# A change to a kernel

A Trainium2 kernel in Tile for eight cores. Each change is traced through the code before it is run; then its result is given, and at the end why.

## The inputs

From the reference program:

~~~python
kernel_name = 'mk_decoder_preln_d1_seqx_r8_6a9439'
~~~

The reference program's inputs, by name, type and shape, before any split over the cores:

~~~text
x: bfloat16 [4, 256, 128]
ctx_1024: bfloat16 [4, 64, 128]
L0_attn_w_qkv: bfloat16 [128, 384]
L0_attn_ln_w: bfloat16 [128]
L0_attn_w_proj: bfloat16 [128, 128]
L0_xattn_ln_gamma: bfloat16 [128]
L0_xattn_ln_beta: bfloat16 [128]
L0_xattn_w_q: bfloat16 [128, 1024]
L0_xattn_w_kv: bfloat16 [128, 2048]
L0_xattn_w_out: bfloat16 [1024, 128]
L0_xattn_b_out: bfloat16 [128]
L0_xattn_gate: bfloat16 [1]
L0_ffn_router_w: bfloat16 [16, 128]
L0_ffn_bias: bfloat16 [16]
L0_ffn_gate_w: bfloat16 [16, 128, 128]
L0_ffn_up_w: bfloat16 [16, 128, 128]
L0_ffn_down_w: bfloat16 [16, 128, 128]
L0_ffn_sh_gate_w: bfloat16 [128, 256]
L0_ffn_sh_up_w: bfloat16 [128, 256]
L0_ffn_sh_down_w: bfloat16 [256, 128]
~~~

## The kernel

This version passes the check below.

~~~python
import ml_dtypes
import numpy as np
import concourse.bass as bass
import concourse.tile as tile
from concourse import mybir
DP = ("core_a", "core_b", "hbm")
F32 = mybir.dt.float32
F32R = mybir.dt.float32r
F16 = mybir.dt.float16
BF = mybir.dt.bfloat16
I32 = mybir.dt.int32
ALU = mybir.AluOpType
ACT = mybir.ActivationFunctionType
AX = mybir.AxisListType
def input_shard_spec():
    return {
        "x": (("core_a", "core_b"), "hbm", None),
        "ctx_1024": (("core_a", "core_b"), None, None),
    }
def _consts():
    p = np.arange(128)
    mask_t = np.where((p[:, None] % 32) > np.arange(32)[None, :], -1e30, 0.0)
    mask_s = np.where(np.arange(32)[None, :] > (p[:, None] % 32), -1e30, 0.0)
    ones_bd = (p[:, None] // 32 == (np.arange(128)[None, :] // 8) % 4).astype(np.float64)
    blk2 = (p[:, None] // 64 == np.arange(2)[None, :]).astype(np.float64)
    c = np.concatenate([mask_t, mask_s, ones_bd, blk2], axis=1)
    return np.ascontiguousarray(c.astype(ml_dtypes.bfloat16))
def kernel(tc: tile.TileContext, ins: dict, outs: list) -> None:
    nc = tc.nc
    sp = nc.sync
    P = 128
    cst = nc.inline_tensor(_consts(), name="kconsts")
    low = nc.inline_tensor(
        np.ascontiguousarray(np.broadcast_to(np.r_[-2.0 - np.arange(16) * 2.0**-19, 3e38], (128, 17)).astype(np.float32)), name="klow"
    )
    with tc.sbuf_pool(name="sb", bufs=1) as sb, tc.psum_pool(name="ps", bufs=1) as ps:
        def st(shape, dt, name):
            return sb.tile(list(shape), dt, name=name)
        def bank(i, shape, dt, name):
            return ps.tile(list(shape), dt, name=name, tag="b%d" % i)
        mine = st([P, 128], BF, "mine")
        every = st([P, 8, 128], BF, "every")
        ET = mybir.EngineType
        with tc.manual_schedule(engines={ET.PE, ET.DVE, ET.Activation, ET.Pool, ET.SP}):
            _body(tc, nc, ins, st, bank, cst, low, mine)
        with tc.collective(replica_groups=[list(range(8))], shared_outs=[every[:]], sems=1) as cc:
            (recv,) = cc.sems
            cc.remote_dma_broadcast_einops(every[:], mine[:], remote_sem=recv, repeat="R (q i) f -> S (R q) i f", sizes={"i": 8})
            cc.wait_inc(recv, 16, acquire=[every[:]])
        sp.dma_start(out=outs[0][:, :, :].flatten_outer_dims().rearrange("(p i) f -> p i f", i=8), in_=every[:])
def _body(tc, nc, ins, st, bank, cst, low, mine):
    P = 128
    pe, act, dve, pool, sp = nc.tensor, nc.scalar, nc.vector, nc.gpsimd, nc.sync
    x_sb = st([P, 128], BF, "x_sb")
    wqkv = st([P, 384], BF, "wqkv")
    ctx = st([64, 128], BF, "ctx")
    cs_t = st([P, 194], BF, "cs_t")
    lnw = st([P, 128], BF, "lnw")
    wkv = st([P, 2048], BF, "wkv")
    wq2 = st([P, 1024], BF, "wq2")
    wp = st([P, 128], BF, "wp")
    wo2 = st([P, 8, 128], BF, "wo2")
    gb = st([P, 2], BF, "gb")
    gate = st([P, 1], BF, "gate")
    bo = st([P, 1], BF, "bo")
    rw = st([16, 128], BF, "rw")
    rbias = st([P, 16], BF, "rbias")
    masked = st([P, 17], F32, "masked")
    gw = st([P, 18, 128], BF, "gw")
    uw = st([P, 18, 128], BF, "uw")
    dw = st([P, 18, 128], BF, "dw")
    sp.dma_start(out=x_sb[:], in_=ins["x"][:, :, :].flatten_outer_dims())
    act.dma_start(out=wqkv[:], in_=ins["L0_attn_w_qkv"][:, :])
    sp.dma_start(out=ctx[:], in_=ins["ctx_1024"][:, :, :].flatten_outer_dims())
    act.dma_start(out=lnw[:], in_=ins["L0_attn_ln_w"][:].unsqueeze(0).broadcast_to([P, 128]))
    sp.dma_start(out=cs_t[:], in_=cst[:, :])
    sp.dma_start(out=wkv[:], in_=ins["L0_xattn_w_kv"][:, :])
    sp.dma_start(out=wq2[:], in_=ins["L0_xattn_w_q"][:, :])
    sp.dma_start(out=wp[:], in_=ins["L0_attn_w_proj"][:, :])
    sp.dma_start(out=wo2[:], in_=ins["L0_xattn_w_out"][:, :].rearrange("(j p) n -> p j n", p=128))
    sp.dma_start(out=gw[:, 16:18, :], in_=ins["L0_ffn_sh_gate_w"][:, :].rearrange("d (s f) -> d s f", s=2))
    sp.dma_start(out=uw[:, 16:18, :], in_=ins["L0_ffn_sh_up_w"][:, :].rearrange("d (s f) -> d s f", s=2))
    sp.dma_start(out=gw[:, 0:16, :], in_=ins["L0_ffn_gate_w"][:, :, :].rearrange("e d f -> d e f"))
    sp.dma_start(out=uw[:, 0:16, :], in_=ins["L0_ffn_up_w"][:, :, :].rearrange("e d f -> d e f"))
    sp.dma_start(out=dw[:, 16:18, :], in_=ins["L0_ffn_sh_down_w"][:, :].rearrange("(s f) d -> f s d", s=2))
    sp.dma_start(out=dw[:, 0:16, :], in_=ins["L0_ffn_down_w"][:, :, :].rearrange("e f d -> f e d"))
    ident_t = st([P, 128], BF, "ident")
    id16_t = st([P, 128], F16, "id16")
    onesf = st([P, 128], BF, "onesf")
    kh = st([P, 4, 136], F16, "kh")
    kl = st([P, 4, 136], F16, "kl")
    vh = st([P, 128], F16, "vh")
    sel = st([P, 4, 4, 32], F16, "sel")
    qh = st([P, 4, 160], F16, "qh")
    ql = st([P, 4, 160], F16, "ql")
    dve.memset(onesf[:], 1.0)
    pool.affine_select(
        out=ident_t[:], in_=onesf[:], pattern=[[-1, 128]], compare_op=ALU.is_equal, fill=0.0, base=0, channel_multiplier=1
    )
    pool.tensor_copy(id16_t[:], ident_t[:])
    ident, id16, ones = ident_t[:], id16_t[:], onesf[:]
    c5 = st([P, 4], F32, "c5")
    dve.memset(c5[:, 1:2], 1e-10)
    dve.memset(c5[:, 2:3], -0.5)
    for t in (kh, qh, kl, ql):
        dve.memset(t[:].rearrange("p a x -> p (a x)").bitcast(F32), 0.0)
    dve.tensor_copy(sel[:], id16_t[:].rearrange("p (g k) -> p g k", k=32).unsqueeze(2).broadcast_to([P, 4, 4, 32]))
    pool.dma_start(out=rw[:], in_=ins["L0_ffn_router_w"][:, :])
    pool.dma_start(out=gate[:], in_=ins["L0_xattn_gate"][:].unsqueeze(0).broadcast_to([P, 1]))
    pool.dma_start(out=gb[:, 0:1], in_=ins["L0_xattn_ln_gamma"][:].unsqueeze(1))
    pool.dma_start(out=gb[:, 1:2], in_=ins["L0_xattn_ln_beta"][:].unsqueeze(1))
    w2 = st([P, 128], F32, "w2")
    pool.tensor_tensor(out=w2[:], in0=lnw[:], in1=lnw[:], op=ALU.mult)
    pool.dma_start(out=rbias[:], in_=ins["L0_ffn_bias"][:].unsqueeze(0).broadcast_to([P, 16]))
    mask_t = cs_t[:, 0:32]
    mask_s = cs_t[:, 32:64]
    ones_bd = cs_t[:, 64:192]
    blk2 = cs_t[:, 192:194]
    act.preload_act_table_set("natural_log_exp_and_others")
    def kview(t):
        return t[:, :, 0:128].rearrange("p a (r e) -> p a r e", e=32)[:, :, :, 0:8]
    def qview(t):
        return t[:, :, 0:32]
    def kflat(t, a):
        return t[:].rearrange("p a x -> p (a x)")[:, a * 128:(a + 1) * 128]
    fill_rhs = ones.unsqueeze(1).broadcast_to([P, 2, 128])
    wcount = [0]
    def warm(n, b, m=128):
        t = bank(b, [P, 256], F32, "warm%d" % wcount[0])
        wcount[0] += 1
        for k in range(n):
            pe.matmul(t[0:m, :], ones[:, 0:m], fill_rhs, start=True, stop=True)
    warm(8, 7)
    xT_ps = bank(0, [P, 128], BF, "xT_ps")
    pe.transpose(xT_ps[:], x_sb[:], ident)
    xT = st([P, 128], BF, "xT")
    dve.tensor_copy(xT[:], xT_ps[:])
    warm(1, 7)
    cs_ps, csb, qkv = {}, {}, {}
    for c, o, cb, qb in (("k", 128, 2, 1), ("q", 0, 4, 5), ("v", 256, 6, 0)):
        cs_t2 = bank(cb, [P, 128], F32, "cs_" + c)
        qkv_t = bank(qb, [P, 128], F32, "qkv_" + c)
        cs_ps[c], qkv[c] = cs_t2, qkv_t
        pe.matmul(cs_t2[:], ones, wqkv[:, o:o + 128], start=True, stop=True)
        pe.matmul(qkv_t[:], xT[:], wqkv[:, o:o + 128], start=True, stop=True)
        csb[c] = st([P, 128], F32, "csb_" + c)
        act.copy(csb[c][:], cs_t2[:])
    cT_ps = bank(2, [P, 64], BF, "cT_ps")
    pe.transpose(cT_ps[:], ctx[:], ident[0:64, 0:64])
    cT = st([P, 64], BF, "cT")
    ST = [bank(3, [P, 256], F32, "STa"), bank(7, [P, 256], F32, "STb")]
    for t in ST:
        pe.matmul(t[:], ident, mask_t.unsqueeze(1).broadcast_to([P, 8, 32]), start=True, stop=False)
    warm(4, 4)
    stt = st([P, 6], F32, "stt")
    mv = st([P, 2], F32, "mv")
    nmu = st([P, 1], F32, "nmu")
    epsp = st([P, 1], F32, "epsp")
    kc = st([P, 128], F32, "kc")
    qc = st([P, 128], F32, "qc")
    vc = st([P, 128], F32, "vc")
    ss = st([P, 2], F32, "ss")
    ssq = st([P, 1], F32, "ssq")
    junk = st([P, 2, 128], F32, "junk")
    dve.bn_stats(stt[:], x_sb[:])
    dve.bn_aggr(mv[:], stt[:])
    dve.tensor_scalar(out=nmu[:], in0=mv[:, 0:1], scalar1=-1.0, scalar2=None, op0=ALU.mult)
    dve.tensor_scalar(out=epsp[:], in0=mv[:, 1:2], scalar1=1e-5, scalar2=1e-6, op0=ALU.add, op1=ALU.mult)
    dve.tensor_scalar(out=ss[:, 1:2], in0=mv[:, 1:2], scalar1=1e-5, scalar2=128.0 * (1.0 - 1e-6), op0=ALU.add, op1=ALU.mult)
    def center(dst, c):
        dve.scalar_tensor_tensor(out=dst[:], in0=csb[c][:], scalar=nmu[:], in1=qkv[c][:], op0=ALU.mult, op1=ALU.add)
    lnk = st([P, 2], F32, "lnk")
    lnq = st([P, 1], F32, "lnq")
    rk = st([P, 2], F32, "rk")
    rq = st([P, 1], F32, "rq")
    center(kc, "k")
    act.activation(out=junk[:, 1, :], in_=kc[:], func=ACT.Square, accum_out=ss[:, 0:1])
    center(qc, "q")
    dve.scalar_tensor_tensor(out=junk[:, 0, :], in0=qc[:], scalar=1.0, in1=qc[:], op0=ALU.mult, op1=ALU.mult, accum_out=ssq[:])
    act.activation(out=lnk[:], in_=ss[:], func=ACT.Ln, bias=epsp[:], scale=1.0 / 128)
    act.activation(out=lnq[:], in_=ssq[:], func=ACT.Ln, bias=epsp[:], scale=1.0 / 128)
    act.activation(out=rk[:], in_=lnk[:], func=ACT.Exp, scale=-0.5)
    act.activation(out=rq[:], in_=lnq[:], func=ACT.Exp, scale=-0.5)
    kw = st([P, 128], F32, "kw")
    center(vc, "v")
    dve.scalar_tensor_tensor(out=kw[:], in0=kc[:], scalar=float(8.0**-0.5), in1=w2[:], op0=ALU.mult, op1=ALU.mult)
    kr = "p (r a d) -> p a r d"
    qr = "p (r e) -> p r e"
    kw_v = kw[:].rearrange(kr, r=4, a=4)
    dve.tensor_scalar(out=kview(kh), in0=kw_v, scalar1=rk[:, 0:1], scalar2=None, op0=ALU.mult)
    act.activation(out=qview(qh), in_=qc[:].rearrange(qr, r=4), func=ACT.Copy, scale=rq[:])
    act.activation(out=vh[:], in_=vc[:], func=ACT.Copy, scale=rk[:, 1:2])
    kn = st([P, 128], F32, "kn")
    qn = st([P, 128], F32, "qn")
    dve.tensor_scalar(out=kn[:], in0=kw[:], scalar1=rk[:, 0:1], scalar2=None, op0=ALU.mult)
    dve.tensor_copy(cT[:], cT_ps[:])
    dve.tensor_tensor(out=kview(kl), in0=kn[:].rearrange(kr, r=4, a=4), in1=kview(kh), op=ALU.subtract)
    pool.tensor_scalar(out=qn[:], in0=qc[:], scalar1=rq[:], scalar2=None, op0=ALU.mult)
    pool.tensor_tensor(out=qview(ql), in0=qn[:].rearrange(qr, r=4), in1=qview(qh), op=ALU.subtract)
    pool.dma_start(out=bo[:], in_=ins["L0_xattn_b_out"][:].unsqueeze(1))
    pool.dma_start(out=masked[:], in_=low[:, :])
    def gv(t):
        return t[:].rearrange("p g (a k) -> p a g k", k=32)
    def pv(t, o):
        return t[:, o:o + 4, :].rearrange("p a (g k) -> p a g k", k=32)
    S = [bank(1, [P, 256], F32, "Sa"), None]
    thk_ps = bank(0, [P, 4, 128], F16, "thk_ps")
    tlk_ps = bank(2, [P, 4, 128], F16, "tlk_ps")
    kTh = st([P, 4, 128], F16, "kTh")
    qTh = st([P, 4, 128], F16, "qTh")
    kTl = st([P, 4, 128], F16, "kTl")
    qTl = st([P, 4, 128], F16, "qTl")
    mask_s8 = mask_s.unsqueeze(1).broadcast_to([P, 8, 32])
    pe.matmul(S[0][:], ident, mask_s8, start=True, stop=False)
    warm(1, 6)
    thq_ps = bank(4, [P, 4, 128], F16, "thq_ps")
    def transpose4(dst, src):
        for a in range(4):
            pe.transpose(dst[:, a, :], kflat(src, a), id16)
    transpose4(thk_ps, kh)
    transpose4(thq_ps, qh)
    transpose4(tlk_ps, kl)
    k2_ps = bank(5, [P, 8, 64], F32, "k2_ps")
    def k2_mm(lo, hi):
        for j in range(lo, hi):
            pe.matmul(k2_ps[:, j, :], wkv[:, 128 * j:128 * j + 128], cT[:], start=True, stop=True)
    k2_mm(0, 4)
    tlq_ps = bank(6, [P, 4, 128], F16, "tlq_ps")
    transpose4(tlq_ps, ql)
    k2_mm(4, 8)
    k2 = st([P, 8, 64], F16, "k2")
    v2 = st([P, 8, 64], F16, "v2")
    tg = st([P, 2], F32, "tg")
    bt = st([P, 1], F16, "bt")
    wsum = st([P, 1], F32, "wsum")
    wpc = st([P, 128], F16, "wpc")
    dve.tensor_copy(gv(kTh), pv(thk_ps, 0))
    dve.tensor_copy(gv(qTh), pv(thq_ps, 0))
    act.activation(out=tg[:, 0:1], in_=gate[:], func=ACT.Exp, scale=2.0)
    act.copy(gv(kTl), pv(tlk_ps, 0))
    dve.tensor_copy(gv(qTl), pv(tlq_ps, 0))
    act.activation(out=k2[:], in_=k2_ps[:], func=ACT.Copy, scale=0.125)
    act.activation(out=junk[:, 0, :], in_=wp[:], func=ACT.Copy, scale=-1.0 / 128, accum_out=wsum[:])
    S[1] = bank(0, [P, 256], F32, "Sb")
    pe.matmul(S[1][:], ident, mask_s8, start=True, stop=False)
    def gcols(g):
        return slice(128 * (g % 2), 128 * (g % 2) + 128)
    for g in range(4):
        pe.matmul(S[g // 2][:, gcols(g)], qTh[:, g, :], kTh[:, g, :], start=False, stop=(g % 2 == 1))
    for kt, qt in ((kTh, qTh), (kTl, qTh), (kTh, qTl)):
        for g in range(4):
            pe.matmul(ST[g // 2][:, gcols(g)], kt[:, g, :], qt[:, g, :], start=False, stop=False)
    nm = [st([P, 8], BF, "nm%d" % i) for i in range(2)]
    PT = [st([P, 2, 128], F16, "PT%d" % i) for i in range(2)]
    for i in range(2):
        dve.tensor_reduce(nm[i][:], S[i][:].rearrange("p (g k) -> p g k", k=32), axis=AX.X, op=ALU.max, negate=True)
        for g in range(2):
            for a in range(4):
                pe.matmul(
                    ST[i][32 * a:32 * a + 32, gcols(g)],
                    nm[i][:, 4 * g + a:4 * g + a + 1].broadcast_to([P, 32]),
                    ident,
                    start=False,
                    stop=(g == 1),
                )
        act.activation(out=PT[i][:].rearrange("p g c -> p (g c)"), in_=ST[i][:], func=ACT.Exp)
    act.activation(out=wpc[:], in_=wp[:], func=ACT.Identity, bias=wsum[:])
    vbh = st([P, 4, 128], F16, "vbh")
    vbh_ps = bank(4, [P, 4, 128], F32, "vbh_ps")
    for g in range(4):
        pe.matmul(vbh_ps[:, g, :], sel[:, g, :, :].rearrange("p a k -> p (a k)"), vh[:], start=True, stop=True)
    wqT_ps = bank(1, [P, 4, 128], BF, "wqT_ps")
    wqT2_ps = bank(6, [P, 4, 128], BF, "wqT2_ps")
    for j in range(4):
        pe.transpose(wqT_ps[:, j, :], wq2[:, 128 * j:128 * j + 128], ident)
    wqT = st([P, 8, 128], BF, "wqT")
    dve.tensor_scalar(out=tg[:, 0:1], in0=tg[:, 0:1], scalar1=1.0, scalar2=None, op0=ALU.add)
    dve.reciprocal(tg[:, 1:2], tg[:, 0:1])
    dve.tensor_scalar(out=tg[:, 0:1], in0=tg[:, 1:2], scalar1=-2.0, scalar2=1.0, op0=ALU.mult, op1=ALU.add)
    dve.tensor_tensor(out=vbh[:], in0=vbh_ps[:], in1=ones_bd.unsqueeze(1).broadcast_to([P, 4, 128]), op=ALU.mult)
    dve.tensor_copy(wqT[:, 0:4, :], wqT_ps[:])
    L_ps = bank(2, [P, 128], F32, "L_ps")
    for i in range(2):
        for r in range(4):
            pe.matmul(
                L_ps[32 * r:32 * r + 32, 64 * i:64 * i + 64],
                ones_bd[:, 32 * r:32 * r + 32],
                PT[i][:, :, 32 * r:32 * r + 32],
                start=True,
                stop=True,
            )
    x1t = bank(5, [P, 128], F32, "x1")
    x1 = x1t[:]
    pe.matmul(x1, ident, x_sb[:], start=True, stop=False, skip_group_check=True)
    rL = st([P, 128], F32, "rL")
    lnL = st([P, 128], F32, "lnL")
    act.activation(out=lnL[:], in_=L_ps[:], func=ACT.Ln)
    act.activation(out=rL[:], in_=lnL[:], func=ACT.Exp, scale=-1.0)
    for j in range(4):
        pe.transpose(wqT2_ps[:, j, :], wq2[:, 512 + 128 * j:640 + 128 * j], ident)
    yT = bank(3, [P, 128], F32, "yT")
    for g in range(4):
        for r in range(4):
            o = yT[32 * r:32 * r + 32, 32 * g:32 * g + 32]
            pe.matmul(o, vbh[:, g, 32 * r:32 * r + 32], PT[g // 2][:, g % 2, 32 * r:32 * r + 32], start=True, stop=True)
    v2_ps = bank(7, [P, 8, 64], F32, "v2_ps")
    idr = st([P, 128], F32R, "idr")
    pool.tensor_copy(idr[:], ident)
    cm = st([P, 128], BF, "cm")
    pool.tensor_scalar(out=cm[:], in0=ident, scalar1=-1.0 / 128, scalar2=None, op0=ALU.add)
    gbf = st([P, 2], F32, "gbf")
    pool.tensor_copy(gbf[:], gb[:])
    beta = st([P, 1], F16, "beta")
    pool.tensor_copy(beta[:], gb[:, 1:2])
    gs = st([P, 8], F32, "gs")
    pool.memset(gs[:, 4:8], -3e38)
    th1 = st([P, 17], F32, "th1")
    pool.memset(th1[:, 16:17], 2e-20)
    yn = st([P, 128], F16, "yn")
    dve.tensor_tensor(out=yn[:], in0=yT[:], in1=rL[:], op=ALU.mult)
    dve.tensor_copy(wqT[:, 4:8, :], wqT2_ps[:])
    G = st([P, 2, 512], F16, "G")
    U = st([P, 2, 4, 128], F16, "U")
    gps = [bank(2, [P, 8, 64], F32, "gp0"), bank(0, [P, 8, 64], F32, "gp1")]
    def g_mm(hf):
        for j in range(4 * hf, 4 * hf + 4):
            for par in range(2):
                pe.matmul(
                    gps[par][:, j, :], wqT[64 * par:64 * par + 64, j, :], k2[64 * par:64 * par + 64, j, :], start=True, stop=True
                )
    g_mm(0)
    for j in range(8):
        pe.matmul(v2_ps[:, j, :], wkv[:, 1024 + 128 * j:1024 + 128 * j + 128], cT[:], start=True, stop=True)
    act.copy(v2[:], v2_ps[:])
    pe.matmul(x1, yn[:], wp[:], start=False, stop=True, skip_group_check=True)
    x1T_t = bank(3, [P, 128], F32, "x1T")
    x1T = x1T_t[:]
    pe.matmul(x1T, cm[:], xT[:], start=True, stop=False, skip_group_check=True)
    pe.matmul(x1T, wpc[:], yn[:], start=False, stop=True, skip_group_check=True)
    xg = st([P, 128], F32, "xg")
    rwT_ps = bank(4, [P, 16], BF, "rwT_ps")
    pe.transpose(rwT_ps[:], rw[:], ident[0:16, 0:16])
    rwT = st([P, 16], BF, "rwT")
    g_mm(1)
    seen = st([P, 8], F32, "seen")
    touched = [0]
    def touch(src):
        i = touched[0]
        touched[0] += 1
        dve.tensor_copy(seen[:, i:i + 1], src)
    def layer_stats(src, tag):
        s6 = st([P, 6], F32, "s6" + tag)
        m2 = st([P, 2], F32, "m2" + tag)
        dve.bn_stats(s6[:], src)
        dve.bn_aggr(m2[:], s6[:])
        return m2
    ups = [bank(6, [P, 4, 128], F32, "up0"), bank(7, [P, 4, 128], F32, "up1")]
    for par in range(2):
        for j in range(8):
            h2 = j % 2
            pe.matmul(
                ups[par][64 * h2:64 * h2 + 64, j // 2, :],
                v2[64 * par:64 * par + 64, j, :],
                wo2[64 * par:64 * par + 64, j, :],
                start=True,
                stop=True,
            )
    mv2 = layer_stats(x1, "b")
    dve.tensor_copy(G[:, 0, :], gps[0][:].rearrange("p j k -> p (j k)"))
    ln2 = st([P, 1], F32, "ln2")
    rstd2 = st([P, 1], F16, "rstd2")
    act.activation(out=ln2[:], in_=mv2[:, 1:2], func=ACT.Ln, bias=c5[:, 1:2], scale=1.0 + 1e-5)
    act.activation(out=rwT[:], in_=rwT_ps[:], func=ACT.Copy, scale=0.5)
    act.activation(out=rstd2[:], in_=ln2[:], func=ACT.Exp, scale=-0.5)
    act.activation(out=xg[:], in_=x1T, func=ACT.Copy, scale=gbf[:, 0:1])
    act.copy(G[:, 1, :], gps[1][:].rearrange("p j k -> p (j k)"))
    rB2 = bank(4, [P, 128], F32, "rB2")
    pe.matmul(rB2[:], rstd2[:].broadcast_to([P, 128]), id16, start=True, stop=True)
    xnT = st([P, 128], F16, "xnT")
    touch(xg[:, 0:1])
    dve.tensor_tensor(out=xnT[:], in0=rB2[:], in1=xg[:], op=ALU.mult)
    xnB = st([P, 128], F16, "xnB")
    act.activation(out=xnB[:], in_=xnT[:], func=ACT.Identity, bias=gbf[:, 1:2])
    act.activation(out=U[:, 0, :, :], in_=ups[0][:], func=ACT.Copy, scale=tg[:, 0:1])
    dve.tensor_scalar(out=U[:, 1, :, :], in0=ups[1][:], scalar1=tg[:, 0:1], scalar2=None, op0=ALU.mult)
    S2 = [bank(1, [P, 512], F32, "S2a"), None]
    STA = bank(2, [P, 4, 128], F32, "STA")
    ST2 = [STA[:, 0:2, :], STA[:, 2:4, :], None, None]
    def st2_mm(q, rhs, first):
        for k in range(2):
            o = 256 * (q % 2) + 128 * k
            pe.matmul(ST2[q][:, k, :], G[:, q // 2, o:o + 128], rhs, start=first and q == 0 and k == 0, stop=False)
    def st2_mm64(q, rhs, first):
        for k in range(2):
            for h2 in range(2):
                o = 256 * (q % 2) + 128 * k + 64 * h2
                pe.matmul(
                    ST2[q][64 * h2:64 * h2 + 64, k, :], G[:, q // 2, o:o + 64], rhs, start=first and k == 0, stop=False
                )
    beta_b = beta[:].broadcast_to([P, 128])
    pe.matmul(S2[0][:], beta_b, G[:, 0, :], start=True, stop=False)
    st2_mm(0, beta_b, True)
    st2_mm(1, beta_b, True)
    pe.matmul(S2[0][:], xnT[:], G[:, 0, :], start=False, stop=True)
    st2_mm(0, xnT[:], False)
    st2_mm(1, xnT[:], False)
    S2[1] = bank(4, [P, 512], F32, "S2b")
    pe.matmul(S2[1][:], xnB[:], G[:, 1, :], start=True, stop=True)
    rs_ps = bank(0, [P, 16], F32, "rs_ps")
    pe.matmul(rs_ps[:], ones, rwT[:], start=True, stop=True)
    nrs = st([P, 16], F32, "nrs")
    act.activation(out=nrs[:], in_=rs_ps[:], func=ACT.Copy, scale=-1.0)
    nm2 = [st([P, 4], BF, "nm2_%d" % q) for q in range(4)]
    PTA = st([P, 4, 128], F16, "PTA")
    PT2 = [PTA[:, 0:2, :], PTA[:, 2:4, :]] + [st([P, 2, 128], F16, "PT2_%d" % q)[:] for q in (2, 3)]
    rlA = st([P, 8], F16, "rlA")
    rl = [rlA[:, 0:4], rlA[:, 4:8]] + [st([P, 4], F16, "rl_%d" % q)[:] for q in (2, 3)]
    PN = [st([P, 2, 128], F16, "PN_%d" % q) for q in range(4)]
    l_ps = [None] * 4
    rlB = [None] * 4
    LB = [0, 1, 4, 2]
    def row_max(q):
        o = 256 * (q % 2)
        dve.tensor_reduce(
            nm2[q][:], S2[q // 2][:, o:o + 256].rearrange("p (h k) -> p h k", k=64), axis=AX.X, op=ALU.max, negate=True
        )
    def sub_max(q):
        for j in range(4):
            h2 = j % 2
            pe.matmul(
                ST2[q][64 * h2:64 * h2 + 64, j // 2, :],
                nm2[q][:, j:j + 1].broadcast_to([P, 64]),
                ident,
                start=False,
                stop=(j >= 2 and q > 0),
            )
    def denominators_mm(q, n):
        l_ps[q] = bank(LB[q], [P, 2 * n], F32, "l_ps%d" % q)
        for k in range(n):
            for th2 in range(2):
                pe.matmul(
                    l_ps[q][64 * th2:64 * th2 + 64, 2 * k:2 * k + 2],
                    (PTA if q == 0 else PT2[q])[:, k, 64 * th2:64 * th2 + 64],
                    blk2,
                    start=True,
                    stop=True,
                )
    def recip(q):
        with nc.allow_low_precision(reason="fp16 softmax denominators"):
            dve.reciprocal(rlA[:] if q == 0 else rl[q], l_ps[q][:])
    def spread(q):
        rlB[q] = bank(LB[q], [P, 2, 128], F16, "rlB%d" % q)
        for j in range(4):
            h2 = j % 2
            pe.transpose(rlB[q][64 * h2:64 * h2 + 64, j // 2, :], rl[q][:, j:j + 1].broadcast_to([P, 64]), id16)
    def norm_p(q):
        dve.tensor_tensor(out=PN[q][:], in0=rlB[q][:], in1=PT2[q], op=ALU.mult)
    row_max(0)
    for q in (2, 3):
        ST2_t = bank(4 + q, [P, 2, 128], F32, "ST2_%d" % q)
        ST2[q] = ST2_t[:]
    sub_max(0)
    st2_mm64(2, xnB[:], True)
    row_max(1)
    sub_max(1)
    st2_mm64(3, xnB[:], True)
    act.activation(out=PTA[:], in_=STA[:], func=ACT.Exp)
    row_max(2)
    row_max(3)
    lgm2 = st([P, 16], F16, "lgm2")
    dve.tensor_scalar(out=lgm2[:], in0=nrs[:], scalar1=mv2[:, 0:1], scalar2=-1.0, op0=ALU.mult, op1=ALU.mult)
    dve.tensor_scalar(out=bt[:], in0=bo[:], scalar1=tg[:, 0:1], scalar2=None, op0=ALU.mult)
    for q in (2, 3):
        sub_max(q)
        act.activation(out=PT2[q], in_=ST2[q], func=ACT.Exp)
    act.preload_act_table_set("silu_and_others")
    denominators_mm(0, 4)
    denominators_mm(2, 2)
    recip(0)
    recip(2)
    for h in range(2):
        o = slice(64 * h, 64 * h + 64)
        pe.matmul(x1t[o, :], bt[:].broadcast_to([P, 64]), id16, start=False, stop=False, skip_group_check=True)
        pe.matmul(x1T_t[o, :], id16_t[:, o], bt[:].broadcast_to([P, 128]), start=False, stop=False, skip_group_check=True)
    warm(1, 6, 64)
    denominators_mm(3, 2)
    recip(3)
    for q in range(4):
        spread(q)
        norm_p(q)
    def u_mm(q):
        for k in range(2):
            for h in range(2):
                pe.matmul(
                    x1t[64 * h:64 * h + 64, :],
                    PN[q][:, k, 64 * h:64 * h + 64],
                    U[:, q // 2, 2 * (q % 2) + k, :],
                    start=False,
                    stop=(q == 3 and k == 1),
                    skip_group_check=True,
                )
    def uT_mm(q):
        for k in range(2):
            for h in range(2):
                pe.matmul(
                    x1T_t[64 * h:64 * h + 64, :],
                    U[:, q // 2, 2 * (q % 2) + k, 64 * h:64 * h + 64],
                    PN[q][:, k, :],
                    start=False,
                    stop=(q == 3 and k == 1),
                    skip_group_check=True,
                )
    u_mm(0)
    uT_mm(0)
    u_mm(1)
    u_mm(2)
    u_mm(3)
    uT_mm(1)
    uT_mm(2)
    uT_mm(3)
    bias2 = st([P, 4, 2, 4], F32, "bias2")
    bias2v = bias2[:].rearrange("p g d e -> p g (d e)")
    for d in range(2):
        pool.tensor_scalar(
            out=bias2[:, :, d, :], in0=rbias[:].rearrange("p (g e) -> p g e", e=4), scalar1=2.0, scalar2=1.0, op0=ALU.mult, op1=ALU.add
        )
    s63 = st([P, 6], F32, "s6c")
    mv3 = st([P, 2], F32, "m2c")
    xh = st([P, 128], BF, "xh")
    xl = st([P, 128], BF, "xl")
    dve.bn_stats(s63[:], x1)
    act.copy(xh[:], x1T)
    dve.bn_aggr(mv3[:], s63[:])
    rstd3 = st([P, 1], F32R, "rstd3")
    v3 = st([P, 1], F32, "v3")
    dve.tensor_scalar(out=v3[:], in0=mv3[:, 1:2], scalar1=1e-5, scalar2=None, op0=ALU.add)
    pool.tensor_tensor(out=rstd3[:], in0=v3[:], in1=c5[:, 2:3], op=ALU.pow)
    lgm3 = st([P, 16], F16, "lgm3")
    dve.tensor_scalar(out=lgm3[:], in0=nrs[:], scalar1=mv3[:, 0:1], scalar2=None, op0=ALU.mult)
    dmur = st([P, 1], F16, "dmur")
    dve.tensor_tensor(out=dmur[:], in0=mv2[:, 0:1], in1=mv3[:, 0:1], op=ALU.subtract)
    dve.tensor_tensor(out=xl[:], in0=x1T, in1=xh[:], op=ALU.subtract)
    warm(3, 7)
    lg = bank(4, [P, 16], F32, "lg")
    pe.matmul(lg[:], id16, lgm2[:], start=True, stop=False)
    pe.matmul(lg[:], xh[:], rwT[:], start=False, stop=False)
    pe.matmul(lg[:], id16, lgm3[:], start=False, stop=False)
    pe.matmul(lg[:], xl[:], rwT[:], start=False, stop=True)
    pe.matmul(x1T, dmur[:].broadcast_to([P, 128]), id16, start=False, stop=True, skip_group_check=True)
    xc = st([P, 128], F32, "xc")
    rB3 = bank(0, [P, 128], F32, "rB3")
    pe.matmul(rB3[:], rstd3[:].broadcast_to([P, 128]), idr[:], start=True, stop=True)
    th = st([P, 16], F32, "th")
    act.activation(out=th[:], in_=lg[:], func=ACT.Tanh, scale=rstd3[:].bitcast(F32))
    dve.tensor_copy(xc[:], x1T)
    warm(3, 7)
    hT = st([P, 128], BF, "hT")
    s2 = st([P, 4, 2, 4], F32, "s2")
    thv = th[:].rearrange("p (g e) -> p g e", e=4)
    dve.tensor_tensor(out=s2[:], in0=thv.unsqueeze(2).broadcast_to([P, 4, 2, 4]), in1=bias2[:], op=ALU.add)
    dve.tensor_tensor(out=hT[:], in0=rB3[:], in1=xc[:], op=ALU.mult)
    grp = [(16, 2), (0, 4), (4, 4), (8, 4), (12, 4)]
    GB = [3, 1, 2, 0, 2]
    UB = [3, 6, 7, 1, 0]
    gp_t, up_t, sg_t, a1_t, us_t, a2_t = [{} for _ in range(6)]
    def gateup(i):
        gate_mm(i)
        up_mm(i)
    def gate_mm(i):
        e0, n = grp[i]
        if i == 0:
            both = bank(3, [P, 4, 128], F32, "gups0")
            gp_t[0], up_t[0] = both[:, 0:2, :], both[:, 2:4, :]
        else:
            gp_t[i] = bank(GB[i], [P, n, 128], F32, "gps%d" % i)
        for k in range(n):
            pe.matmul(gp_t[i][:, k, :], gw[:, e0 + k, :], hT[:], start=True, stop=True)
    def up_mm(i):
        e0, n = grp[i]
        if i > 0:
            up_t[i] = bank(UB[i], [P, n, 128], F32, "ups%d" % i)
        for k in range(n):
            pe.matmul(up_t[i][:, k, :], uw[:, e0 + k, :], hT[:], start=True, stop=True)
    def silu(i):
        sg_t[i] = st([P, grp[i][1], 128], BF, "sg%d" % i)
        act.activation(out=sg_t[i][:], in_=gp_t[i][:], func=ACT.Silu)
    def up_copy(i):
        us_t[i] = st([P, grp[i][1], 128], BF, "us%d" % i)
        act.copy(us_t[i][:], up_t[i][:])
    def a1(i, eng):
        a1_t[i] = st([P, grp[i][1], 128], BF, "a1%d" % i)
        eng.tensor_tensor(out=a1_t[i][:], in0=us_t[i][:] if i in us_t else up_t[i][:], in1=sg_t[i][:], op=ALU.mult)
    s2f = s2[:].rearrange("p g d e -> p g (d e)")
    pr = st([P, 4, 6], F32, "pr")
    dve.tensor_tensor(out=pr[:, :, 0:4], in0=s2f[:, :, 0:4], in1=s2f[:, :, 1:5], op=ALU.add)
    dve.tensor_tensor(out=pr[:, :, 4:6], in0=s2f[:, :, 0:2], in1=s2f[:, :, 2:4], op=ALU.add)
    dve.tensor_scalar(out=th1[:, 0:16], in0=th[:], scalar1=1.0, scalar2=None, op0=ALU.add)
    dve.tensor_reduce(gs[:, 0:4], pr[:], axis=AX.X, op=ALU.max)
    gate_mm(1)
    silu(1)
    gate_mm(2)
    silu(2)
    up_mm(2)
    up_copy(2)
    a1(2, pool)
    up_mm(1)
    gate_mm(3)
    silu(3)
    t8 = st([P, 8], F32, "t8")
    dve.max(t8[:], gs[:])
    gm = st([P, 4], I32, "gm")
    dve.tensor_scalar(out=gm[:], in0=gs[:, 0:4], scalar1=t8[:, 1:2], scalar2=None, op0=ALU.is_ge)
    dve.copy_predicated(
        masked[:, 0:16].rearrange("p (g e) -> p g e", e=4), gm[:].unsqueeze(2).broadcast_to([P, 4, 4]), s2f[:, :, 0:4]
    )
    e8 = st([P, 8], F32, "e8")
    dve.max(e8[:], masked[:, 0:16])
    tw = st([P, 17], BF, "tw")
    tws = st([P, 1], F32, "tws")
    dve.scalar_tensor_tensor(out=tw[:], in0=masked[:], scalar=e8[:, 3:4], in1=th1[:], op0=ALU.is_ge, op1=ALU.mult, accum_out=tws[:])
    cB = [None] * 5
    def spread_cw(g, b):
        cB[g] = bank(b, [P, 4, 128], BF, "cB%d" % g)
        for k in range(4):
            e = 4 * g - 4 + k
            pe.transpose(cB[g][:, k, :], tw[:, e:e + 1].broadcast_to([P, 128]), ident)
    def down(i, src, acc, first, last):
        e0, n = grp[i]
        for k in range(n):
            pe.matmul(acc, src[:, k, :], dw[:, e0 + k, :], start=first and k == 0, stop=last and k == n - 1, skip_group_check=True)
    up_mm(3)
    spread_cw(1, 4)
    a1(1, dve)
    gateup(0)
    silu(0)
    up_copy(0)
    a1(0, pool)
    spread_cw(3, 6)
    gate_mm(4)
    silu(4)
    up_mm(4)
    up_copy(4)
    x2s = st([P, 128], F32, "x2s")
    routed = bank(7, [P, 128], F32, "routed")
    def a2(i, lo=0, hi=4):
        if lo == 0:
            a2_t[i] = st([P, 4, 128], BF, "a2%d" % i)
        dve.tensor_tensor(out=a2_t[i][:, lo:hi, :], in0=cB[i][:, lo:hi, :], in1=a1_t[i][:, lo:hi, :], op=ALU.mult)
    rt1 = st([P, 1], F32, "rt1")
    rtw = st([P, 1], F32, "rtw")
    touch(cB[1][:, 3, 0:1])
    a2(1)
    spread_cw(2, 4)
    dve.reciprocal(rt1[:], tws[:])
    a1(3, dve)
    touch(cB[3][:, 3, 0:1])
    a2(3)
    down(1, a2_t[1], routed[:], True, False)
    spread_cw(4, 1)
    down(0, a1_t[0], x1, False, True)
    act.activation(out=rtw[:], in_=rt1[:], func=ACT.Copy, scale=2.5)
    act.copy(x2s[:], x1)
    down(3, a2_t[3], routed[:], False, False)
    a2(2)
    down(2, a2_t[2], routed[:], False, False)
    a1(4, dve)
    touch(cB[4][:, 3, 0:1])
    a2(4, 0, 3)
    a2(4, 3, 4)
    touch(x2s[:, 0:1])
    down(4, a2_t[4], routed[:], False, True)
    dve.scalar_tensor_tensor(out=mine[:], in0=routed[:], scalar=rtw[:], in1=x2s[:], op0=ALU.mult, op1=ALU.add)
~~~

## The check

Each version is built for the chip and then run in the instruction-level simulator with its race detector on. The run must end, and the outputs must be finite and agree with the reference within bounds. A version can fail by a data race, a semaphore race, a deadlock, NaN or inf, wrong values, a read of memory that it has not written, or a refusal by the build. The simulator fills memory that was never written with NaN and refuses most reads of bytes that still belong to an earlier tile. Tile gives a tile its slot at its first write; tiles of one tag take their slots in the order in which the code first writes them, while other ready work may be reordered; a deadlock over slots is found when the kernel is built.

## Change 1, to the kernel above

~~~diff
--- before.py
+++ after.py
@@ -333,8 +333,8 @@
         pe.matmul(v2_ps[:, j, :], wkv[:, 1024 + 128 * j:1024 + 128 * j + 128], cT[:], start=True, stop=True)
     act.copy(v2[:], v2_ps[:])
     pe.matmul(x1, yn[:], wp[:], start=False, stop=True, skip_group_check=True)
-    x1T_t = bank(3, [P, 128], F32, "x1T")
-    x1T = x1T_t[:]
+    x1T_t = bank(3, [P, 144], F32, "x1T")
+    x1T = x1T_t[:, 0:128]
     pe.matmul(x1T, cm[:], xT[:], start=True, stop=False, skip_group_check=True)
     pe.matmul(x1T, wpc[:], yn[:], start=False, stop=True, skip_group_check=True)
     xg = st([P, 128], F32, "xg")
@@ -384,12 +384,22 @@
     act.activation(out=U[:, 0, :, :], in_=ups[0][:], func=ACT.Copy, scale=tg[:, 0:1])
     dve.tensor_scalar(out=U[:, 1, :, :], in0=ups[1][:], scalar1=tg[:, 0:1], scalar2=None, op0=ALU.mult)
     S2 = [bank(1, [P, 512], F32, "S2a"), None]
-    STA = bank(2, [P, 4, 128], F32, "STA")
-    ST2 = [STA[:, 0:2, :], STA[:, 2:4, :], None, None]
+    pool.tensor_scalar(out=bt[:], in0=bo[:], scalar1=tg[:, 0:1], scalar2=None, op0=ALU.mult)
+    bias2 = st([P, 4, 2, 4], F32, "bias2")
+    bias2v = bias2[:].rearrange("p g d e -> p g (d e)")
+    for d in range(2):
+        pool.tensor_scalar(
+            out=bias2[:, :, d, :], in0=rbias[:].rearrange("p (g e) -> p g e", e=4), scalar1=2.0, scalar2=1.0, op0=ALU.mult, op1=ALU.add
+        )
+    ST2 = [None] * 4
+    def st2_bank(q, b):
+        t = bank(b, [P, 2, 128], F32, "ST2_%d" % q)
+        ST2[q] = t[:]
+    st2_bank(0, 2)
     def st2_mm(q, rhs, first):
         for k in range(2):
             o = 256 * (q % 2) + 128 * k
-            pe.matmul(ST2[q][:, k, :], G[:, q // 2, o:o + 128], rhs, start=first and q == 0 and k == 0, stop=False)
+            pe.matmul(ST2[q][:, k, :], G[:, q // 2, o:o + 128], rhs, start=first and k == 0, stop=False)
     def st2_mm64(q, rhs, first):
         for k in range(2):
             for h2 in range(2):
@@ -399,26 +409,23 @@
                 )
     beta_b = beta[:].broadcast_to([P, 128])
     pe.matmul(S2[0][:], beta_b, G[:, 0, :], start=True, stop=False)
+    pe.matmul(x1T_t[:, 128:144], ones, rwT[:], start=False, stop=True, skip_group_check=True)
     st2_mm(0, beta_b, True)
-    st2_mm(1, beta_b, True)
     pe.matmul(S2[0][:], xnT[:], G[:, 0, :], start=False, stop=True)
     st2_mm(0, xnT[:], False)
-    st2_mm(1, xnT[:], False)
     S2[1] = bank(4, [P, 512], F32, "S2b")
     pe.matmul(S2[1][:], xnB[:], G[:, 1, :], start=True, stop=True)
-    rs_ps = bank(0, [P, 16], F32, "rs_ps")
-    pe.matmul(rs_ps[:], ones, rwT[:], start=True, stop=True)
+    st2_bank(1, 0)
+    st2_mm(1, xnB[:], True)
     nrs = st([P, 16], F32, "nrs")
-    act.activation(out=nrs[:], in_=rs_ps[:], func=ACT.Copy, scale=-1.0)
+    act.activation(out=nrs[:], in_=x1T_t[:, 128:144], func=ACT.Copy, scale=-1.0)
     nm2 = [st([P, 4], BF, "nm2_%d" % q) for q in range(4)]
-    PTA = st([P, 4, 128], F16, "PTA")
-    PT2 = [PTA[:, 0:2, :], PTA[:, 2:4, :]] + [st([P, 2, 128], F16, "PT2_%d" % q)[:] for q in (2, 3)]
-    rlA = st([P, 8], F16, "rlA")
-    rl = [rlA[:, 0:4], rlA[:, 4:8]] + [st([P, 4], F16, "rl_%d" % q)[:] for q in (2, 3)]
+    PT2 = [st([P, 2, 128], F16, "PT2_%d" % q)[:] for q in range(4)]
+    rl = [st([P, 4], F16, "rl_%d" % q)[:] for q in range(4)]
     PN = [st([P, 2, 128], F16, "PN_%d" % q) for q in range(4)]
     l_ps = [None] * 4
     rlB = [None] * 4
-    LB = [0, 1, 4, 2]
+    LB = [1, 2, 4, 0]
     def row_max(q):
         o = 256 * (q % 2)
         dve.tensor_reduce(
@@ -432,22 +439,22 @@
                 nm2[q][:, j:j + 1].broadcast_to([P, 64]),
                 ident,
                 start=False,
-                stop=(j >= 2 and q > 0),
+                stop=(j >= 2),
             )
-    def denominators_mm(q, n):
-        l_ps[q] = bank(LB[q], [P, 2 * n], F32, "l_ps%d" % q)
-        for k in range(n):
+    def denominators_mm(q):
+        l_ps[q] = bank(LB[q], [P, 4], F32, "l_ps%d" % q)
+        for k in range(2):
             for th2 in range(2):
                 pe.matmul(
                     l_ps[q][64 * th2:64 * th2 + 64, 2 * k:2 * k + 2],
-                    (PTA if q == 0 else PT2[q])[:, k, 64 * th2:64 * th2 + 64],
+                    PT2[q][:, k, 64 * th2:64 * th2 + 64],
                     blk2,
                     start=True,
                     stop=True,
                 )
     def recip(q):
         with nc.allow_low_precision(reason="fp16 softmax denominators"):
-            dve.reciprocal(rlA[:] if q == 0 else rl[q], l_ps[q][:])
+            dve.reciprocal(rl[q], l_ps[q][:])
     def spread(q):
         rlB[q] = bank(LB[q], [P, 2, 128], F16, "rlB%d" % q)
         for j in range(4):
@@ -456,38 +463,41 @@
     def norm_p(q):
         dve.tensor_tensor(out=PN[q][:], in0=rlB[q][:], in1=PT2[q], op=ALU.mult)
     row_max(0)
-    for q in (2, 3):
-        ST2_t = bank(4 + q, [P, 2, 128], F32, "ST2_%d" % q)
-        ST2[q] = ST2_t[:]
+    def exp_p(q):
+        act.activation(out=PT2[q], in_=ST2[q], func=ACT.Exp)
+    st2_bank(2, 6)
+    st2_bank(3, 7)
+    row_max(0)
     sub_max(0)
+    exp_p(0)
     st2_mm64(2, xnB[:], True)
     row_max(1)
     sub_max(1)
+    exp_p(1)
     st2_mm64(3, xnB[:], True)
-    act.activation(out=PTA[:], in_=STA[:], func=ACT.Exp)
     row_max(2)
     row_max(3)
     lgm2 = st([P, 16], F16, "lgm2")
     dve.tensor_scalar(out=lgm2[:], in0=nrs[:], scalar1=mv2[:, 0:1], scalar2=-1.0, op0=ALU.mult, op1=ALU.mult)
-    dve.tensor_scalar(out=bt[:], in0=bo[:], scalar1=tg[:, 0:1], scalar2=None, op0=ALU.mult)
-    for q in (2, 3):
-        sub_max(q)
-        act.activation(out=PT2[q], in_=ST2[q], func=ACT.Exp)
+    sub_max(2)
+    exp_p(2)
+    denominators_mm(0)
+    sub_max(3)
+    exp_p(3)
     act.preload_act_table_set("silu_and_others")
-    denominators_mm(0, 4)
-    denominators_mm(2, 2)
+    denominators_mm(1)
     recip(0)
+    recip(1)
+    spread(0)
+    norm_p(0)
+    denominators_mm(2)
     recip(2)
-    for h in range(2):
-        o = slice(64 * h, 64 * h + 64)
-        pe.matmul(x1t[o, :], bt[:].broadcast_to([P, 64]), id16, start=False, stop=False, skip_group_check=True)
-        pe.matmul(x1T_t[o, :], id16_t[:, o], bt[:].broadcast_to([P, 128]), start=False, stop=False, skip_group_check=True)
-    warm(1, 6, 64)
-    denominators_mm(3, 2)
+    spread(1)
+    denominators_mm(3)
     recip(3)
-    for q in range(4):
-        spread(q)
-        norm_p(q)
+    norm_p(1)
+    spread(2)
+    norm_p(2)
     def u_mm(q):
         for k in range(2):
             for h in range(2):
@@ -503,7 +513,7 @@
         for k in range(2):
             for h in range(2):
                 pe.matmul(
-                    x1T_t[64 * h:64 * h + 64, :],
+                    x1T_t[64 * h:64 * h + 64, 0:128],
                     U[:, q // 2, 2 * (q % 2) + k, 64 * h:64 * h + 64],
                     PN[q][:, k, :],
                     start=False,
@@ -511,19 +521,16 @@
                     skip_group_check=True,
                 )
     u_mm(0)
+    for h in range(2):
+        o = slice(64 * h, 64 * h + 64)
+        pe.matmul(x1t[o, :], bt[:].broadcast_to([P, 64]), id16, start=False, stop=False, skip_group_check=True)
+        pe.matmul(x1T_t[o, 0:128], id16_t[:, o], bt[:].broadcast_to([P, 128]), start=False, stop=False, skip_group_check=True)
     uT_mm(0)
-    u_mm(1)
-    u_mm(2)
-    u_mm(3)
-    uT_mm(1)
-    uT_mm(2)
-    uT_mm(3)
-    bias2 = st([P, 4, 2, 4], F32, "bias2")
-    bias2v = bias2[:].rearrange("p g d e -> p g (d e)")
-    for d in range(2):
-        pool.tensor_scalar(
-            out=bias2[:, :, d, :], in0=rbias[:].rearrange("p (g e) -> p g e", e=4), scalar1=2.0, scalar2=1.0, op0=ALU.mult, op1=ALU.add
-        )
+    spread(3)
+    norm_p(3)
+    for q in range(1, 4):
+        u_mm(q)
+        uT_mm(q)
     s63 = st([P, 6], F32, "s6c")
     mv3 = st([P, 2], F32, "m2c")
     xh = st([P, 128], BF, "xh")
~~~

### Trace

1. The hunks, in order.
   - x1T_t grows from [P,128] to [P,144] in bank 3, and `x1T` becomes its columns 0:128.
   - `bt` moves from DVE to Pool, and `bias2` moves earlier on Pool. STA (bank 2) is replaced by the tiles ST2_0 and ST2_1, and all four tiles ST2_0..3 are now made by `st2_bank`. The start flag of `st2_mm` changes.
   - The row-sum matmul goes to `x1T_t[:, 128:144]` and rs_ps (bank 0) is gone. ST2_1 goes to bank 0 and is fed by xnB. PTA and rlA are split per q. LB becomes [1, 2, 4, 0].
   - `sub_max` stop flags, `denominators_mm(q)` and `recip` are simplified.
   - The softmax schedule is reordered, `row_max(0)` appears twice, and a warm on bank 6 is dropped.
   - uT_mm writes 0:128, the bt matmuls follow u_mm(0), and spread(3) comes late.

2. Does the row-sum matmul, `start=False` into columns 128:144, add onto stale data?
   - Bank 3 held STa (256 columns) and then yT (128 columns), so columns 128..143 carry old bytes and set bits.
   - The first writer of x1T_t is `pe.matmul(x1T, cm[:], xT[:], start=True, ...)` over 128 partitions.
   - The Trainium skill's PSUM page says that such a matmul clears the bits of the whole 2 KiB bank on every quadrant it writes, whichever bytes it covers. The later matmuls on x1T set only columns 0..127.
   - Columns 128..143 therefore have clear bits, and `pe.matmul(x1T_t[:, 128:144], ones, rwT[:], start=False...)` overwrites. 144·4 = 576 bytes fit in the bank. The clear done by the cm matmul closes this.

3. Is that matmul ordered with its neighbours in bank 3?
   - ACT reads x1T for xg earlier in the code, and ACT reads 128:144 for nrs later. The next PE writes to the bank are the bt and uT matmuls.
   - Tile orders a pair of engines on one bank of one tensor, so each of these gets a wait. rwT is written by ACT before xg, so the bytes exist under that name.
   - The shape [128,16] agrees with nrs. No later writer touches 128:144, since the bt and uT lines were narrowed to `0:128`.

4. ST2 accumulation.
   - For q=0: `st2_mm(0, beta_b, True)` has k=0 start=True, which clears bank 2. k=1 has start=False on clear bits and overwrites. xnT with first=False then adds to both halves.
   - For q=1: bank 0, k=0 start=True, k=1 overwrite, with o = 256 and 384. Its rhs is xnB = xnT + beta, so a single pass equals the old two.
   - Does the maximum for q=1 still match? nm2[1] comes from S2[0] built with beta and xnT apart. A shift of fp16-rounding size in the maximum cancels, because the numerators and denominators both come from the same PT2[1].
   - q=2 and q=3 already rested on xnB in the same precision, so the value change is small.
   - sub_max: j=2,3 have stop=True for every q. j=0,1 cover k=0 and j=2,3 cover k=1, rows 64·h2, and the exp follows all four.

5. Bank lifetimes; here it is enough that each tile loses its last accessor before the next first write in code order.
   - Bank 0: gp1 (read by `act.copy(G[:, 1, :]...)`), ST2_1 (exp_p(1)), l_ps3, rlB3, rB3. den(3) is after exp_p(1); rB3 is after norm_p(3).
   - Bank 1: S2a is read by both row_max(0) calls and by row_max(1); den(0) is after them. Then rlB0, and gps1 much later.
   - Bank 2: gp0 (DVE copy to G), ST2_0 (exp_p(0)), l_ps1, rlB1. den(1) is after exp_p(0).
   - Bank 4: rB2, S2b (row_max 2 and 3), l_ps2, rlB2, lg. den(2) is after row_max(3).
   - Bank 6: up0, read by ACT for U, then ST2_2, then the FFN tiles. Bank 7: up1, read by DVE, ST2_3, then a warm after exp_p(3).
   - No earlier tile is touched after its successor's first write.

6. Can the interleaved PE and DVE orders form a cycle?
   - PE: den0, sub_max3, den1, spread0, den2, spread1, den3, spread2, u0, bt, uT0, spread3, then u and uT for 1..3.
   - DVE: recip0, recip1, norm0, recip2, recip3, norm1, norm2, norm3.
   - spread0 needs recip0, which needs den0. recip3 needs den3, which follows spread1, which needs recip1. norm1 sits after recip3 but only needs spread1. Slot waits: spread1 on bank 2 needs recip1; spread3 on bank 0 needs recip3.
   - Every edge points back in code order, so there is no cycle. uT_mm(q) reads PN[q] after norm_p(q) for each of 0..3.

7. Is the second `row_max(0)` a fault? It writes nm2[0] again from the same finished S2[0] columns 0:256, both on DVE before sub_max(0). The value is identical; it costs time only.

8. Indices of the denominators. For each q, l_ps is [P,4], columns 2k..2k+1, rows 64·th2. With k=0,1 all four columns and 128 rows are written. rl[q] is [P,4], and spread reads j=0..3 as column j into rows 64·(j%2), block j//2. Formerly q=0 and q=1 took columns 0:4 and 4:8 of rlA, so the mapping agrees.

9. Pool moves.
   - bt reads bo (DMA on the Pool queue) and tg[:,0:1], whose final DVE write is earlier; all operands are in SBUF, as the skill demands of GpSimd.
   - bias2 reads rbias, loaded earlier, and is read only at s2. bt is first read at the bt matmuls, later in the code.
   - x1 and x1T accumulate, so placing bt after u_mm(0) only reorders the sum.

10. Stale names and tables. No printed line still uses STA, PTA, rlA, rs_ps or two-argument `denominators_mm`. All four Exp calls come before the preload of `silu_and_others`. The reciprocals stay under `allow_low_precision`. SBUF totals hardly move.

11. Forecast. The riskiest new access is the start=False write to columns 128:144 of bank 3; the start=True cm matmul that clears the whole bank closes it. The slot chains and value mappings also hold, leaving only a small doubt about rounding in the q=1 scores or a group rule. A pass is expected.

Verdict before the run: it passes the check (chance of passing: 90 in 100).

### Result

The version passed the check.

## Why change 1 passed

A near version deadlocked:

~~~text
concourse.bass_interp.DeadlockException: Deadlock detected!
Tile rs_ps_509 (needed by I-510, InstMatmult from kernel.py::420) is waiting for a slot of tag 'b0' of pool 'ps' (bufs=1); all of that tag's slots are held by ST2_1_506.
If the tiles on a line above must be live at the same time, raise bufs= for their tag or give some of them another tag.
Core 0, ins I-512, InstActivation from kernel.py::422 deadlocked waiting for instruction I-510, InstMatmult from kernel.py::420 to complete in instruction I-512
Core 0, ins I-533, InstMatmult from kernel.py::438 deadlocked waiting for instruction I-510, InstMatmult from kernel.py::420 to start in instruction I-533
[cut]
~~~

From that version to this one:

~~~diff
--- before.py
+++ after.py
@@ -334,6 +334,6 @@
     act.copy(v2[:], v2_ps[:])
     pe.matmul(x1, yn[:], wp[:], start=False, stop=True, skip_group_check=True)
-    x1T_t = bank(3, [P, 128], F32, "x1T")
-    x1T = x1T_t[:]
+    x1T_t = bank(3, [P, 144], F32, "x1T")
+    x1T = x1T_t[:, 0:128]
     pe.matmul(x1T, cm[:], xT[:], start=True, stop=False, skip_group_check=True)
     pe.matmul(x1T, wpc[:], yn[:], start=False, stop=True, skip_group_check=True)
@@ -410,4 +410,5 @@
     beta_b = beta[:].broadcast_to([P, 128])
     pe.matmul(S2[0][:], beta_b, G[:, 0, :], start=True, stop=False)
+    pe.matmul(x1T_t[:, 128:144], ones, rwT[:], start=False, stop=True, skip_group_check=True)
     st2_mm(0, beta_b, True)
     pe.matmul(S2[0][:], xnT[:], G[:, 0, :], start=False, stop=True)
@@ -417,8 +418,6 @@
     st2_bank(1, 0)
     st2_mm(1, xnB[:], True)
-    rs_ps = bank(0, [P, 16], F32, "rs_ps")
-    pe.matmul(rs_ps[:], ones, rwT[:], start=True, stop=True)
     nrs = st([P, 16], F32, "nrs")
-    act.activation(out=nrs[:], in_=rs_ps[:], func=ACT.Copy, scale=-1.0)
+    act.activation(out=nrs[:], in_=x1T_t[:, 128:144], func=ACT.Copy, scale=-1.0)
     nm2 = [st([P, 4], BF, "nm2_%d" % q) for q in range(4)]
     PT2 = [st([P, 2, 128], F16, "PT2_%d" % q)[:] for q in range(4)]
@@ -515,5 +514,5 @@
             for h in range(2):
                 pe.matmul(
-                    x1T_t[64 * h:64 * h + 64, :],
+                    x1T_t[64 * h:64 * h + 64, 0:128],
                     U[:, q // 2, 2 * (q % 2) + k, 64 * h:64 * h + 64],
                     PN[q][:, k, :],
@@ -526,5 +525,5 @@
         o = slice(64 * h, 64 * h + 64)
         pe.matmul(x1t[o, :], bt[:].broadcast_to([P, 64]), id16, start=False, stop=False, skip_group_check=True)
-        pe.matmul(x1T_t[o, :], id16_t[:, o], bt[:].broadcast_to([P, 128]), start=False, stop=False, skip_group_check=True)
+        pe.matmul(x1T_t[o, 0:128], id16_t[:, o], bt[:].broadcast_to([P, 128]), start=False, stop=False, skip_group_check=True)
     uT_mm(0)
     spread(3)
~~~

The riskiest place is the slot of tag `b0`. The rule comes from the message and the code: with bufs=1, a tile waits until the previous tile of its tag has no accessor left.

In the near version `st2_bank(1, 0)` and `st2_mm(1, xnB[:], True)` came first, and then `rs_ps = bank(0, ...)` with its matmul. ST2_1 is freed only after `exp_p(1)`, which needs `sub_max(1)`, and that stands later on PE. PE stays at the rs_ps matmul, so the message says that rs_ps_509 waits while ST2_1_506 holds the slot. I-533, likely a `sub_max(0)` matmul, waits for I-510 to start, and I-512, the `nrs` activation, waits for it to complete.

The passing version writes the sums into `x1T_t[:, 128:144]`, in a tile that bank 3 already holds, so no new slot is needed. The start=False write is safe because the `cm` matmul has start=True on 128 partitions and clears the bits of the whole 2 KiB bank, as the Trainium skill's PSUM page states. In the kernel before the change, rs_ps followed gp1 in bank 0, whose last reader `act.copy(G[:, 1, :], ...)` needed no later PE work.

On a chip. No chip run of this version is shown, and a pass in the simulator leaves that open.

The trace in hindsight. One remark in step 2 is false: columns 128..143 carried old bytes but no set bits, because the matmuls into `yT` have start=True and together write all four quadrants, so they had already cleared the bits of the whole bank 3 after STa. The conclusion of step 2 stands, since the `cm` matmul clears the bank again and the later writes to x1T set only columns 0..127. Steps 5 and 6 decide the slot question: bank 0 runs gp1, ST2_1, l_ps3, rlB3, rB3, with `denominators_mm(3)` after `exp_p(1)`. Step 2 decides the values: 144·4 = 576 bytes fit in 2 KiB and the clear covers columns 128 to 143. Recounted, the PE and DVE orders of step 6 agree with the code.

The trace lists rs_ps as removed but never tests what it would do after ST2_1 in bank 0, which is the hazard the near run shows. The result settles, in the simulator, the doubt about rounding in the q=1 scores and the doubt about a group rule. The trace named no second fault.

To carry over. When a one-buffer PSUM tag gains a longer-lived tile under `manual_schedule`, check that every later tile of that tag is first written only after the instructions that the release of the earlier one needs on the engine that writes it, in that engine's issue order. When columns are added to a live accumulator instead, check which start=True matmul cleared their bits.
